# Projection-bias addition moved from the vector engine to the GpSimd engine, with the residual-add semaphores renamed to match

A Trainium2 kernel in raw Bass, reviewed for correctness before it was run.

## The reference

~~~python
import numpy as np
import jax
import jax.numpy as jnp
def _softmax(x, axis=-1):
    return jax.nn.softmax(x, axis=axis)
def _gelu(x):
    return jax.nn.gelu(x, approximate=True)
def _silu(x):
    return jax.nn.silu(x)
def _sigmoid(x):
    return jax.nn.sigmoid(x)
def _layernorm(x, axis=-1, eps=1e-05):
    m = jnp.mean(x, axis=axis, keepdims=True)
    v = jnp.var(x, axis=axis, keepdims=True)
    return (x - m) / jnp.sqrt(v + eps)
def _scatter_add(tgt, idx, src, axis=0):
    return tgt.at[idx].add(src)
def _segment_sum(src, seg, n):
    return jax.ops.segment_sum(src, seg, n)
kernel_name = 'mk_xattn_ffn_d1_seqx_r4_db7af0'
def setup_inputs(seed: int=0):
    np.random.seed(seed)
    _w = jnp.asarray
    def _rec_inputs():
        import jax
        import jax.numpy as jnp
        _rk = jax.random.key(seed)
        x = -0.0005207 + 1.001 * jax.random.normal(jax.random.fold_in(_rk, 1), (8, 256, 256), jnp.float32)
        _lenS = 256 - jax.random.randint(jax.random.fold_in(_rk, 7), (8,), 0, max(1, 256 // 4) + 1, jnp.int32)
        _lenS2 = 77 - jax.random.randint(jax.random.fold_in(_rk, 8), (8,), 0, max(1, 77 // 4) + 1, jnp.int32)
        _ctx_1024P = jax.random.normal(jax.random.fold_in(_rk, 11), (8, 16, 256), jnp.float32)
        _ctx_1024c = jax.random.dirichlet(jax.random.fold_in(_rk, 511), 0.3 * jnp.ones((16,), jnp.float32), (8, 77))
        _ctx_1024t = jnp.einsum('bsk,bkd->bsd', _ctx_1024c, _ctx_1024P)
        _ctx_1024t = _ctx_1024t * jax.lax.rsqrt(jnp.mean(jnp.square(_ctx_1024t)) + 1e-12) * 0.953939
        ctx_1024 = -1.39393e-06 + 0.999914 * (_ctx_1024t + 0.3 * jax.random.normal(jax.random.fold_in(_rk, 611), (8, 77, 256), jnp.float32))
        itok_BxS_0_1023 = jax.random.randint(jax.random.fold_in(_rk, 12), (8, 256), 0, 256, jnp.int32)
        itok_BxS2_0_2047 = jax.random.randint(jax.random.fold_in(_rk, 13), (8, 77), 0, 512, jnp.int32)
        return (x, ctx_1024, itok_BxS_0_1023, itok_BxS2_0_2047)
    x, ctx_1024, itok_BxS_0_1023, itok_BxS2_0_2047 = _rec_inputs()
    def _L0_xattn_setup():
        import jax, jax.numpy as jnp
        import numpy as np
        DIM = 256
        H = 16
        HD = DIM // H
        SCALE = HD ** (-0.5)
        LAMBDA_INIT = 0.1
        EPS = 1e-06
        def _split_heads(x, B, N):
            return x.reshape(B, N, H, HD).transpose(0, 2, 1, 3)
        key0 = jax.random.key(seed)
        ks = jax.random.split(key0, 12)
        B, Nq, Nk = (2, 256, 512)
        w = 0.02
        inp = {'query': jax.random.normal(ks[0], (B, Nq, DIM), jnp.float32), 'key': jax.random.normal(ks[1], (B, Nk, DIM), jnp.float32), 'value': jax.random.normal(ks[2], (B, Nk, DIM), jnp.float32), 'qpos': jax.random.randint(ks[3], (B, Nq), 0, Nq, jnp.int32), 'kpos': jax.random.randint(ks[4], (B, Nk), 0, Nk, jnp.int32), 'q1_w': jax.random.normal(ks[5], (DIM, DIM), jnp.float32) * w, 'q2_w': jax.random.normal(ks[6], (DIM, DIM), jnp.float32) * w, 'kv1_w': jax.random.normal(ks[7], (2 * DIM, DIM), jnp.float32) * w, 'kv2_w': jax.random.normal(ks[8], (2 * DIM, DIM), jnp.float32) * w, 'proj_w': jax.random.normal(ks[9], (DIM, DIM), jnp.float32) * w, 'proj_b': jnp.zeros((DIM,), jnp.float32), 'norm_w': jnp.ones((DIM,), jnp.float32), 'lambda_1': jnp.ones((1, H, 1, 1), jnp.float32), 'lambda_2': jnp.full((1, H, 1, 1), 1.0 - LAMBDA_INIT * (1.0 / 12.0), jnp.float32)}
        return inp
    _L0_xattn_all = _L0_xattn_setup()
    _L0_xattn_in = {k: v for k, v in _L0_xattn_all.items() if k in ('q1_w', 'q2_w', 'kv1_w', 'kv2_w', 'proj_w', 'proj_b', 'norm_w', 'lambda_1', 'lambda_2')}
    del _L0_xattn_all
    def _L0_ffn_setup():
        import jax, jax.numpy as jnp
        import numpy as np
        TOP_K = 2
        key = jax.random.key(seed)
        k1, k2, k3, k4 = jax.random.split(key, 4)
        B, S, H, I, E = (2, 512, 256, 1024, 8)
        return {'hidden_states': jax.random.normal(k1, (B, S, H), jnp.float32), 'gate_w': jax.random.normal(k2, (E, H), jnp.float32) * 0.02, 'gate_up_proj': jax.random.normal(k3, (E, 2 * I, H), jnp.float32) * 0.02, 'down_proj': jax.random.normal(k4, (E, H, I), jnp.float32) * 0.02}
    _L0_ffn_all = _L0_ffn_setup()
    _L0_ffn_in = {k: v for k, v in _L0_ffn_all.items() if k in ('gate_w', 'gate_up_proj', 'down_proj')}
    del _L0_ffn_all
    return {'x': x, 'ctx_1024': ctx_1024, 'itok_BxS_0_1023': itok_BxS_0_1023, 'itok_BxS2_0_2047': itok_BxS2_0_2047, 'L0_xattn_q1_w': _L0_xattn_in['q1_w'], 'L0_xattn_q2_w': _L0_xattn_in['q2_w'], 'L0_xattn_kv1_w': _L0_xattn_in['kv1_w'], 'L0_xattn_kv2_w': _L0_xattn_in['kv2_w'], 'L0_xattn_proj_w': _L0_xattn_in['proj_w'], 'L0_xattn_proj_b': _L0_xattn_in['proj_b'], 'L0_xattn_norm_w': _L0_xattn_in['norm_w'], 'L0_xattn_lambda_1': _L0_xattn_in['lambda_1'], 'L0_xattn_lambda_2': _L0_xattn_in['lambda_2'], 'L0_ffn_gate_w': _L0_ffn_in['gate_w'], 'L0_ffn_gate_up_proj': _L0_ffn_in['gate_up_proj'], 'L0_ffn_down_proj': _L0_ffn_in['down_proj']}
def reference(x, ctx_1024, itok_BxS_0_1023, itok_BxS2_0_2047, L0_xattn_q1_w, L0_xattn_q2_w, L0_xattn_kv1_w, L0_xattn_kv2_w, L0_xattn_proj_w, L0_xattn_proj_b, L0_xattn_norm_w, L0_xattn_lambda_1, L0_xattn_lambda_2, L0_ffn_gate_w, L0_ffn_gate_up_proj, L0_ffn_down_proj):
    import jax
    import jax.numpy as jnp
    def _L0_xattn_ref(query, key, value, qpos, kpos, q1_w, q2_w, kv1_w, kv2_w, proj_w, proj_b, norm_w, lambda_1, lambda_2):
        import jax, jax.numpy as jnp
        import numpy as np
        DIM = 256
        H = 16
        HD = DIM // H
        SCALE = HD ** (-0.5)
        LAMBDA_INIT = 0.1
        EPS = 1e-06
        def _split_heads(x, B, N):
            return x.reshape(B, N, H, HD).transpose(0, 2, 1, 3)
        B, Nq, C = query.shape
        Nk = key.shape[1]
        q1 = _split_heads(query @ q1_w.T, B, Nq)
        q2 = _split_heads(query @ q2_w.T, B, Nq)
        kv1 = (key @ kv1_w.T).reshape(B, Nk, 2, H, HD).transpose(2, 0, 3, 1, 4)
        k1, v1 = (kv1[0], kv1[1])
        kv2 = (key @ kv2_w.T).reshape(B, Nk, 2, H, HD).transpose(2, 0, 3, 1, 4)
        k2 = kv2[0]
        attn1 = jax.nn.softmax(jnp.einsum('bhqd,bhkd->bhqk', q1, k1) * SCALE, axis=-1)
        attn2 = jax.nn.softmax(jnp.einsum('bhqd,bhkd->bhqk', q2, k2) * SCALE, axis=-1)
        lambda_full = lambda_1 - lambda_2 + LAMBDA_INIT
        diff_attn = attn1 - lambda_full * attn2
        x = jnp.einsum('bhqk,bhkd->bhqd', diff_attn, v1)
        x = x.transpose(0, 2, 1, 3).reshape(B, Nq, C)
        xf = x.astype(jnp.float32)
        xf = xf * jax.lax.rsqrt(jnp.mean(xf * xf, axis=-1, keepdims=True) + EPS) * norm_w
        x = xf.astype(x.dtype)
        return x @ proj_w.T + proj_b
    def _L0_ffn_ref(hidden_states, gate_w, gate_up_proj, down_proj):
        import jax, jax.numpy as jnp
        import numpy as np
        TOP_K = 2
        B, S, H = hidden_states.shape
        E = gate_w.shape[0]
        x = hidden_states.reshape(-1, H)
        T = x.shape[0]
        probs = jax.nn.softmax(x @ gate_w.T, axis=-1)
        w, idx = jax.lax.top_k(probs, TOP_K)
        w = w / jnp.sum(w, axis=-1, keepdims=True)
        combine = jnp.zeros((T, E), x.dtype).at[jnp.arange(T)[:, None], idx].add(w)
        def step(acc, inputs):
            gup, dn, ce = inputs
            g, u = jnp.split(x @ gup.T, 2, axis=-1)
            acc = acc + ce[:, None] * (jax.nn.silu(g) * u @ dn.T)
            return (acc, None)
        out, _ = jax.lax.scan(step, jnp.zeros_like(x), (gate_up_proj, down_proj, combine.T))
        return out.reshape(B, S, H)
    x = x + _L0_xattn_ref(_layernorm(x, axis=-1), ctx_1024, ctx_1024, itok_BxS_0_1023, itok_BxS2_0_2047, L0_xattn_q1_w, L0_xattn_q2_w, L0_xattn_kv1_w, L0_xattn_kv2_w, L0_xattn_proj_w, L0_xattn_proj_b, L0_xattn_norm_w, L0_xattn_lambda_1, L0_xattn_lambda_2)
    x = x + _L0_ffn_ref(_layernorm(x, axis=-1), L0_ffn_gate_w, L0_ffn_gate_up_proj, L0_ffn_down_proj)
    return x
_drawn_inputs = setup_inputs
def setup_inputs(seed=0):
    import zlib
    import numpy as np
    out = dict(_drawn_inputs(seed))
    spreads = {'L0_xattn_proj_b': (0.0, 0.1),
     'L0_xattn_norm_w': (1.0, 0.2),
     'L0_xattn_lambda_1': (1.0, 0.2),
     'L0_xattn_lambda_2': (0.9916666746139526, 0.2)}
    factors = {'L0_xattn_q1_w': 3.952,
     'L0_xattn_q2_w': 8.0,
     'L0_xattn_kv2_w': 8.0,
     'L0_ffn_gate_w': 7.746}
    for name, (base, spread) in spreads.items():
        noise = np.random.default_rng([zlib.crc32(name.encode()), seed]).standard_normal(out[name].shape)
        drawn = base * np.exp(spread * noise) if base else spread * noise
        out[name] = jnp.asarray(drawn.astype(out[name].dtype))
    for name, factor in factors.items():
        out[name] = (out[name] * factor).astype(out[name].dtype)
    return out
~~~

## The kernel before

This version passed the check below.

Parts that the change does not touch are left out, as marked.

~~~python
from contextlib import ExitStack
import numpy as np
import concourse.bass as bass
from concourse import mybir
F32 = mybir.dt.float32
BF16 = mybir.dt.bfloat16
F16 = mybir.dt.float16
I32 = mybir.dt.int32
U32 = mybir.dt.uint32
ALU = mybir.AluOpType
ACT = mybir.ActivationFunctionType
AX = mybir.AxisListType
P = 128
B, S, D = 8, 256, 256
SK = 77
H, HD = 16, 16
E, FF = 8, 1024
T = B * S
TT = T // P
TPB = S // P
KC = D // P
FC = FF // P
CAP = 512
SUB = CAP // P
NS = (2 * T + E * (CAP - 1)) // CAP
NTP = NS * SUB
CANDS = (288, 304, 320, 352, 384, 448, CAP)
NM = (T - 1) // CANDS[0]
SCALE = HD ** -0.5
VW = HD + 1
W1N, W2N = KC * 2 * FF, FC * D
EW = 2 * (W1N + W2N)
CH = 1024
NCH = (W1N + W2N) // CH
EARLY = 4
STG = 2
ATT = [*range(EARLY * NCH), E * NCH - 2, E * NCH - 1]
LATE = [(n, half * CH // 2) for n in range(EARLY * NCH, E * NCH - 2) for half in range(2)]
LSTG = 4
UNITS = (2, 10, 1, 1, 2, 1)
NU = sum(UNITS)
FILL = [FC * s + c for s, chunks in enumerate(((3, 4, 5, 6), (3,), (1, 3, 5, 6, 7), (1, 3, 5, 6, 7), (1, 2, 3, 5, 6, 7), (1, 2, 3, 5, 6, 7))) for c in chunks]
FILL_HI = [k - 1 if k >= 2 * FC and k % FC == 1 else k for k in FILL]
JL = 4
LAST = NTP - SUB
RG = 4
def moe_attention_kernel(nc, x, ctxT, wqT, wkT, wvT, projT, proj_b, norm_w, lam1, lam2, gateT, w1, w2, out):
    ctx = ExitStack()
    with ctx:
        def sb(name, shape, dt):
            return ctx.enter_context(nc.sbuf_tensor(name, shape, dt))
        def sem(name):
            return ctx.enter_context(nc.semaphore(name))
        WE = sb("WE", [P, E, EW], BF16)
        FB = sb("FB", [P, 26624 // 2], BF16)
# ... lines 56 to 77 left out
        VWP = H * VW + 16
# ... lines 79 to 167 left out
        banks = ctx.enter_context(nc.psum_tensor("bank", [P, 8, 512], F32))
# ... lines 169 to 177 left out
        QROWS = 3 * HD + 2
        qd = [nc.dram_tensor(f"q_parts{p}", [2, QROWS, H, S], BF16, kind="Internal").ap() for p in range(2)]
        kd = nc.dram_tensor("k_parts", [2, 3 * HD, H, B * SK], BF16, kind="Internal").ap()
        xs = nc.dram_tensor("x_parts", [T + SUB * P, 2 * D], BF16, kind="Internal").ap()
        wd = nc.dram_tensor("w_parts", [P, 2 * W2N], BF16, kind="Internal").ap()
# ... lines 183 to 186 left out
        wv_in = sem("wv_in")
        smalls_in = sem("smalls_in")
        zq_out = sem("zq_out")
        pads_out = sem("pads_out")
# ... lines 191 to 213 left out
        mx_ready = sem("mx_ready")
        mneg_ready = sem("mneg_ready")
        mt_mm = sem("mt_mm")
        mT_ready = sem("mT_ready")
        m_in = sem("m_in")
        st_mm = sem("st_mm")
        p_ready = sem("p_ready")
        pv_mm = sem("pv_mm")
        ots_ready = sem("ots_ready")
        dt_mm = sem("dt_mm")
        o_ready = sem("o_ready")
        ss_ready = sem("ss_ready")
        rms_var = sem("rms_var")
        rms_ready = sem("rms_ready")
        otr_mm = sem("otr_mm")
        oT_ready = sem("oT_ready")
        pj_mm = sem("pj_mm")
        xd_in = sem("xd_in")
        xm1_ready = sem("xm1_ready")
        xm_ready = sem("xm_ready")
        ln2_stats = sem("ln2_stats")
        ln2_var = sem("ln2_var")
        ln2_rstd = sem("ln2_rstd")
        x2_ready = sem("x2_ready")
        x2h_ready = sem("x2h_ready")
        x2l_ready = sem("x2l_ready")
        x2t_mm = sem("x2t_mm")
        x2T_ready = sem("x2T_ready")
        lg_mm = sem("lg_mm")
        lg_ready = sem("lg_ready")
        w_hi = sem("w_hi")
        w_lo = sem("w_lo")
        route_d = sem("route_d")
        route_a = sem("route_a")
        route_m = sem("route_m")
        route_t = sem("route_t")
        route_w = sem("route_w")
# ... lines 251 to 288 left out
        PE_PLAN = (
            ("DT", 0, -1), ("S", 2, 0), ("SC", 2, 1), ("S", 3, 0), ("X2", 0, -2), ("SC", 3, 1), ("S", 4, 0), ("S", 5, 0), ("PV", 0, 0),
            ("OT", 0, -1), ("S", 6, 0), ("S", 7, 0), ("SC", 4, 1), ("SC", 5, 1), ("DT", 1, -1), ("PJ", 0, -1), ("SC", 6, 1), ("S", 8, 0),
            ("S", 9, 0), ("SC", 7, 1), ("PV", 1, 0), ("XT", 0, 3), ("LG", 0, -2), ("SC", 8, 1), ("SC", 9, 1), ("X2", 1, -2), ("S", 10, 0),
            ("S", 11, 0), ("SC", 10, 1), ("Q", 0, 3), ("SC", 11, 1), ("OT", 1, -1), ("S", 12, 0), ("PV", 2, 0), ("S", 13, 0), ("PJ", 1, -1),
            ("MT", 0, 1), ("S", 14, 0), ("S", 15, 0), ("LG", 1, -2), ("Q", 1, 3), ("PV", 3, 0), ("SC", 0, 2), ("S", 0, 1), ("S", 1, 1), ("SC", 1, 2))
        ACT_PLAN = (
            ("E", 1, 0), ("E", 2, 0), ("E", 3, 0), ("C2", 0, -2), ("XH", 0, -2), ("E", 4, 0), ("E", 5, 0), ("OC", 0, -1), ("E", 6, 0), ("E", 7, 0),
            ("SQ", 0, -1), ("OS", 0, 0), ("H", 2, 0), ("E", 8, 0), ("E", 9, 0), ("OS", 1, 0), ("XC", 0, 3), ("H", 0, 1), ("XH", 1, -2), ("E", 10, 0),
            ("E", 11, 0), ("SQ", 1, -1), ("C2", 1, -2), ("QH", 0, 3), ("OC", 1, -1), ("E", 12, 0), ("E", 13, 0), ("OS", 2, 0), ("MC", 0, 1),
            ("E", 14, 0), ("E", 15, 0), ("H", 1, 1), ("QH", 1, 3), ("OS", 3, 0), ("E", 0, 1))
        DVE_PLAN = (
            ("QL", 1, 2), ("MX", 0, 1), ("MX", 1, 1), ("DV", 0, -1), ("MX", 2, 1), ("MX", 3, 1), ("N2", 1, -2), ("LN", 0, 3), ("MX", 4, 1),
            ("MX", 5, 1), ("DV", 1, -1), ("MX", 6, 1), ("MX", 7, 1), ("P1", 0, -1), ("LC", 0, -2), ("MX", 8, 1), ("MX", 9, 1), ("MX", 10, 1),
            ("P2", 0, -1), ("MX", 11, 1), ("NEG", 0, 1), ("QL", 0, 3), ("XL", 0, -2), ("XL", 1, -2), ("P1", 1, -1), ("N2", 0, -1), ("P2", 1, -1),
            ("LC", 1, -2), ("LS", 0, 4))
        POOL_PLAN = (
            ("L", 9, -1), ("L", 10, -1), ("L", 11, -1), ("L", 0, 0), ("RM", 1, -2), ("L", 1, 0), ("L", 2, 0), ("R2", 0, -2), ("R2", 1, -2),
            ("L", 3, 0), ("RS", 0, 3), ("L", 4, 0), ("L", 5, 0), ("L", 6, 0), ("L", 7, 0), ("RS", 1, 3), ("RM", 0, -1), ("L", 8, 0))
        SP_PLAN = (
            ("QI", 1, 1), ("OX", 0, -3), ("OX", 1, -3), ("W", 2, 0), ("QOH", 0, 2), ("OO", 0, -2), ("XD", 0, -1), ("QOL", 0, 2), ("W", 0, 1),
            ("OO", 1, -2), ("QOH", 1, 2), ("QOL", 1, 2), ("XA", 0, 4), ("W", 1, 1), ("QI", 0, 2), ("SH", 0, 1))
        FIRST = {"XT": 3, "XC": 3, "Q": 2, "QH": 2, "QL": 2, "QOH": 2, "QOL": 2, "QI": 2, "LS": 3, "RS": 3, "LN": 3, "XA": 4, "SC": 1,
                 "MX": 1, "W": 0}
        SPLIT_FIRST = 2
        Z = TT - 4
        PE_END = (("X2", Z), ("DT", Z + 2), ("DT", Z + 3), ("X2", Z + 1), ("LG", Z), ("OT", Z + 2), ("PJ", Z + 2), ("OT", Z + 3), ("LG", Z + 1),
                  ("PJ", Z + 3), ("X2", Z + 2), ("X2", Z + 3), ("LG", Z + 2), ("LG", Z + 3))
        ACT_END = (("C2", Z), ("XH", Z), ("XH", Z + 1), ("SQ", Z + 2), ("OC", Z + 2), ("C2", Z + 1), ("SQ", Z + 3), ("OC", Z + 3), ("C2", Z + 2),
                   ("XH", Z + 2), ("C2", Z + 3), ("XH", Z + 3))
        DVE_END = (("N2", Z + 1), ("XL", Z), ("DV", Z + 2), ("DV", Z + 3), ("LC", Z), ("P1", Z + 2), ("P2", Z + 2), ("LC", Z + 1), ("P1", Z + 3),
                   ("P2", Z + 3), ("XL", Z + 1), ("N2", Z + 2), ("N2", Z + 3), ("XL", Z + 2), ("LC", Z + 2), ("XL", Z + 3), ("LC", Z + 3))
        END_BANK = {("X2", Z + 1): 0, ("LG", Z): 1, ("PJ", Z + 3): 0, ("LG", Z + 1): 4, ("OT", Z + 3): 6, ("X2", Z + 2): 5, ("LG", Z + 2): 2,
                    ("X2", Z + 3): 6, ("LG", Z + 3): 1}
        def bank_no(kind, n):
            return END_BANK.get((kind, n), {"OT": 5, "PJ": 7, "X2": 7, "LG": 5}[kind])
        def steps(plan, end=None):
# ... lines 326 to 358 left out
        def x2T_of(n):
            return oT if n == TT - 1 else x2T
        def gathered(c):
            return y_sb[c % 2].bitcast(BF16) if 2 <= c < 4 else xg[c % 2]
# ... lines 363 to 365 left out
        def _(sp):
# ... lines 367 to 378 left out
            for k in range(KC):
                sp.dma_start(pj_sb[:, k, :], projT[k * P:(k + 1) * P, :]).then_inc(smalls_in, 16)
                sp.dma_start(gate_sb[:, k, :], gateT[k * P:(k + 1) * P, :]).then_inc(smalls_in, 16)
                sp.dma_start(normw[:, k:k + 1], norm_w[k * P:(k + 1) * P, :]).then_inc(smalls_in, 16)
            load_x(1)
            sp.dma_start(bias_bc, proj_b.partition_broadcast(P)).then_inc(smalls_in, 16)
            sp.dma_start(lams[:, 0, :], lam1.partition_broadcast(P)).then_inc(smalls_in, 16)
            sp.dma_start(lams[:, 1, :], lam2.partition_broadcast(P)).then_inc(smalls_in, 16)
            def load_piece(n):
                if n >= STG:
# ... lines 389 to 473 left out
            sp.wait_ge(zero_ready, 1)
            for i in range(SUB):
                sp.dma_start(xs[T + i * P:T + (i + 1) * P, :], o_sb[:, 0, :].bitcast(BF16)).then_inc(pads_out, 16)
                sp.dma_start(out[T + i * P:T + (i + 1) * P, :], o_sb[:, 0, :]).then_inc(pads_out, 16)
            for kind, i, b in steps(SP_PLAN):
                r = b * S + i * P
                if kind == "QI":
                    queries_in(b, i)
                if kind == "QOH":
                    queries_out(b, i)
                if kind == "QOL":
                    queries_lo_out(b, i)
                if kind == "XA":
                    load_x(b)
                if kind == "SH":
                    shifts(b)
                if kind == "XD":
                    if b > 0:
                        sp.wait_ge(xm1_ready, TPB * b)
                    sp.dma_start(xd, x[b * S:(b + 1) * S, :].rearrange("(t p) n -> p t n", p=P)).then_inc(xd_in, 16)
                if kind == "OO":
                    sp.wait_ge(xm_ready, TPB * b + i + 1)
                    sp.dma_start(out[r:r + P, :], xmid[:, i, :]).then_inc(xm_out[i], 16)
                if kind == "XD" and b == B - 1:
                    for j in range(LSTG):
                        load_late(j)
                if kind == "OX":
                    sp.wait_ge(x2l_ready, TPB * b + i + 1)
                    sp.dma_start(xs[r:r + P, :], x2s[:, i].rearrange("p s n -> p (s n)")).then_inc(x2_out[i], 16)
                if kind == "W" and piece_of(b, i) is not None and piece_of(b, i) >= SPLIT_FIRST + STG:
                    load_piece(piece_of(b, i))
            for n in range(EARLY * NCH, len(ATT)):
                park_piece(n)
            def turn_tile(s, i):
                c = SUB * s + i
                sp.wait_ge(xg_in[c % 2], 16 * (c // 2))
                if s >= 2:
# ... lines 511 to 519 left out
            for s in range(NS - 1):
                for half in range(2):
                    if s == E - 2 and half == 1:
                        park_in()
                    for i in range(2):
                        turn_tile(s + 1, 2 * half + i)
                    for j in range(NU, len(LATE)):
                        if FC * s + (0, 3)[half] <= due[j] < FC * s + (3, FC)[half]:
                            load_late(j)
        @block.gpsimd
        def _(pool):
            pool_count = [0]
            def step(ins, n=pool_count):
                ins.then_inc(pool_step, 1)
                n[0] += 1
                pool.wait_ge(pool_step, n[0])
            step(nc.gpsimd.memset(identf[:, :], 0.0))
            nc.gpsimd.affine_select(out=identf[:, :], in_=identf[:, :], compare_op=ALU.not_equal, fill=1.0, base=0,
                                    pattern=[[-1, P]], channel_multiplier=1).then_inc(const_ready, 1)
            step(nc.gpsimd.memset(negh, -0.5))
            def lo_part(n, quarter):
                hi, lo = parts(n)
                c = slice(quarter * CH // 4, (quarter + 1) * CH // 4)
                pool.wait_ge(w_hi, n + 1)
                nc.gpsimd.tensor_tensor(lo[:, c], stage[n % STG][:, c], hi[:, c], ALU.subtract).then_inc(w_lo, 1)
            def routing_constants():
                pool.wait_ge(v_ready, B)
                pool.wait_ge(kd_out, 16 * 6)
                step(nc.gpsimd.memset(r_ones, 1.0))
                nc.gpsimd.iota(r_rank, [[0, TT], [-1, E]], base=E, channel_multiplier=0, allow_small_or_imprecise_dtypes=True).then_inc(rconst_ready, 1)
                nc.gpsimd.iota(r_iota, [[1, P]], base=0, channel_multiplier=0, allow_small_or_imprecise_dtypes=True).then_inc(rconst_ready, 1)
                nc.gpsimd.iota(r_tok, [[P, TT]], base=1, channel_multiplier=1, allow_small_or_imprecise_dtypes=True).then_inc(rconst_ready, 1)
                nc.gpsimd.iota(r_pad.rearrange("p (s i) -> p s i", i=SUB), [[0, NS], [P, SUB]], base=T + 1, channel_multiplier=1, allow_small_or_imprecise_dtypes=True).then_inc(rconst_ready, 1)
                nc.gpsimd.affine_select(out=r_before, in_=r_ones, compare_op=ALU.is_gt, fill=0.0, base=0,
                                        pattern=[[1, P]], channel_multiplier=-1).then_inc(rconst_ready, 1)
                for j, size in enumerate(CANDS):
                    nc.gpsimd.iota(r_multiple[:, j, :], [[size, NM]], base=size, channel_multiplier=0, allow_small_or_imprecise_dtypes=True).then_inc(rconst_ready, 1)
                nc.gpsimd.memset(r_one8, 1.0).then_inc(rconst_ready, 1)
                step(nc.gpsimd.memset(r_reset.rearrange("p e t -> p (e t)"), 1.0))
                nc.gpsimd.memset(r_reset[:, :, 0:1], 0.0).then_inc(rconst_ready, 1)
            def add_epsilon(w, t, src, src_sem, k, mul, eps, done):
                pool.wait_ge(src_sem, k + 1)
                nc.gpsimd.tensor_scalar(veps[:, w, t:t + 1], src, mul, eps, ALU.mult, ALU.add).then_inc(done, 1)
            def inverse_root(w, t, src_sem, k, done):
                pool.wait_ge(src_sem, k + 1)
                nc.gpsimd.tensor_tensor(rstd[:, w, t:t + 1], veps[:, w, t:t + 1], negh[:, 0:1], ALU.pow).then_inc(done, 1)
            def ln1(b):
                for t in range(TPB):
                    add_epsilon(0, t, mv[:, 0, t, 1:2], ln1_stats, TPB * b + t, 1.0, 1e-5, ln1_var)
                    inverse_root(0, t, ln1_var, TPB * b + t, ln1_rstd)
            ln1(0)
            pool.wait_ge(xn_ready, TPB)
            nc.gpsimd.memset(qst[1].rearrange("p h q -> p (h q)").bitcast(F32), 0.0).then_inc(stack1_ready, 1)
            step(nc.gpsimd.memset(kst[1].rearrange("p h n -> p (h n)").bitcast(F32), 0.0))
            nc.gpsimd.memset(kst[1][32:64, :, 0:SK], 1.0).then_inc(stack1_ready, 1)
            nc.gpsimd.memset(kst[1][96:128, :, SK:2 * SK], 1.0).then_inc(stack1_ready, 1)
            pool.wait_ge(stack1_ready, 3)
            ln1(1)
            ln1(2)
            for n in range(SPLIT_FIRST):
                for quarter in range(4):
                    lo_part(n, quarter)
            routing_constants()
            for kind, i, b in steps(POOL_PLAN):
                if kind == "RS":
                    add_epsilon(0, i, mv[:, 0, i, 1:2], ln1_stats, TPB * b + i, 1.0, 1e-5, ln1_var)
                    inverse_root(0, i, ln1_var, TPB * b + i, ln1_rstd)
                if kind == "RM":
                    add_epsilon(2, i, sumsq[:, i:i + 1], ss_ready, TPB * b + i, 1.0 / D, 1e-6, rms_var)
                    inverse_root(2, i, rms_var, TPB * b + i, rms_ready)
                if kind == "R2":
                    add_epsilon(1, i, mv[:, 1, i, 1:2], ln2_stats, TPB * b + i, 1.0, 1e-5, ln2_var)
                    inverse_root(1, i, ln2_var, TPB * b + i, ln2_rstd)
                if kind == "L" and piece_of(b, i // 4) is not None:
                    lo_part(piece_of(b, i // 4), i % 4)
            for i in range(TPB):
                pool.wait_ge(xm_out[i], 16 * B)
                pool.wait_ge(x2_out[i], 16 * B)
            pool.wait_ge(idx_ready, 1)
            def gather(c):
                if c in (4, 5):
                    pool.wait_ge(xgt_mm, c - 3)
                if c >= 6:
                    pool.wait_ge(xg_turned[c % 2], 16 * (c // 2 - 2))
                pool.indirect_dma_start(out=gathered(c), out_offset=None, in_=xs,
                                        in_offset=bass.IndirectOffsetOnAxis(ap=slot_tok[:, c:c + 1].bitcast(U32), axis=0),
                                        ).then_inc((xg_first if 2 <= c < 4 else xg_in)[c % 2], 16)
            def scatter(c):
                pool.wait_ge(y_ready, c + 1)
                if c >= SUB and c % SUB == 0:
                    for p in range(2):
                        pool.wait_ge(y_out[p], 8 * c)
                pool.indirect_dma_start(out=out, out_offset=bass.IndirectOffsetOnAxis(ap=slot_tok[:, c:c + 1].bitcast(U32), axis=0),
                                        in_=result_tile(c), in_offset=None, compute_op=ALU.add).then_inc(y_out[c % 2], 16)
            for c in range(SUB + 2):
                gather(c)
# ... lines 616 to 630 left out
            for p in range(2):
                pool.wait_ge(y_out[p], 8 * NTP)
        @block.scalar
        def _(act):
# ... lines 635 to 671 left out
            def oT_copy(n):
                act.wait_ge(otr_mm, n + 1)
                if n > 0:
                    act.wait_ge(pj_mm, n)
                nc.scalar.activation(oT, bank[bank_no("OT", n)][:, 0:KC * P], ACT.Copy).then_inc(oT_ready, 1)
            def x2_hi(b, i):
                act.wait_ge(x2_ready, TPB * b + i + 1)
# ... lines 679 to 681 left out
            def x2T_copy(n):
                act.wait_ge(x2t_mm, n + 1)
                if n == TT - 1:
                    act.wait_ge(pj_mm, TT)
                elif n > 0:
                    act.wait_ge(lg_mm, n)
                nc.scalar.activation(x2T_of(n), bank[bank_no("X2", n)][:, 0:KC * P], ACT.Copy).then_inc(x2T_ready, 1)
            xnT_copy(0)
            for m in range(4):
# ... lines 691 to 777 left out
        def _(dve):
# ... lines 779 to 845 left out
            q_lo(1, 1)
            dve.wait_ge(smalls_in, 16 * 9)
            for k in range(KC):
                nc.vector.tensor_scalar(pj_sb[:, k, :], pj_sb[:, k, :], normw[:, k:k + 1], None, ALU.mult).then_inc(pj_ready, 1)
            step(nc.vector.tensor_tensor(lams[:, 2, :], lams[:, 1, :], lams[:, 0, :], ALU.subtract))
            step(nc.vector.tensor_scalar(lams[:, 2, :], lams[:, 2, :], -0.1, None, ALU.add))
            ln1_stats_of(2)
            ln1_norm(2)
            for g in range(12):
                maxima(0, g)
            for kind, i, b in steps(DVE_PLAN, DVE_END):
# ... lines 857 to 865 left out
                if kind == "NEG":
                    negate(b)
                if kind == "DV":
                    if n == 0:
                        dve.wait_ge(pads_out, 32 * SUB)
                    dve.wait_ge(dt_mm, n + 1)
                    u = banks[:, 2:4, :] if n == TT - 1 else banks[:, 5:7, :]
                    u = u.rearrange("p a (h d) -> p a h d", h=H)
                    step(nc.vector.reciprocal(rc, u[:, :, :, HD]))
                    step(nc.vector.tensor_tensor(rc[:, 1, :], rc[:, 1, :], lams[:, 2, :], ALU.mult))
                    if n - 1 > 0:
                        dve.wait_ge(pj_mm, n - 1)
                    step(nc.vector.tensor_tensor(o_ab[:, i].rearrange("p a (h d) -> p a h d", h=H), u[:, :, :, 0:HD],
                                                 rc.unsqueeze(3).broadcast_to([P, 2, H, HD]), ALU.mult))
                    nc.vector.tensor_tensor(o_sb[:, i, :], o_ab[:, i, 0, :], o_ab[:, i, 1, :], ALU.add).then_inc(o_ready, 1)
                if kind == "P1":
                    dve.wait_ge(pj_mm, n + 1)
                    dve.wait_ge(rms_ready, n + 1)
                    dve.wait_ge(xd_in, 16 * (b + 1))
                    if b > 0:
                        dve.wait_ge(xm_out[i], 16 * b)
                    nc.vector.scalar_tensor_tensor(out=xmid[:, i, :], in0=bank[bank_no("PJ", n)][:, 0:D], scalar=rstd[:, 2, i:i + 1], in1=xd[:, i, :],
                                                   op0=ALU.mult, op1=ALU.add).then_inc(xm1_ready, 1)
                if kind == "P2":
                    dve.wait_ge(xm1_ready, n + 1)
                    nc.vector.tensor_tensor(xmid[:, i, :], xmid[:, i, :], bias_bc, ALU.add).then_inc(xm_ready, 1)
                    dve.wait_ge(xm_ready, n + 1)
                    step(nc.vector.bn_stats(bn[:, 1, i, :], xmid[:, i, :]))
                    nc.vector.bn_aggr(mv[:, 1, i, :], bn[:, 1, i, :]).then_inc(ln2_stats, 1)
                if kind == "N2":
                    dve.wait_ge(ln2_rstd, n + 1)
                    if b > 0:
                        dve.wait_ge(x2t_mm, TPB * (b - 1) + i + 1)
                        dve.wait_ge(x2l_ready, TPB * (b - 1) + i + 1)
                    nc.vector.tensor_scalar(x2[:, i, :], xmid[:, i, :], mv[:, 1, i, 0:1], rstd[:, 1, i:i + 1],
                                            ALU.subtract, ALU.mult).then_inc(x2_ready, 1)
                if kind == "XL":
                    dve.wait_ge(x2h_ready, n + 1)
                    nc.vector.tensor_tensor(x2s[:, i, 1, :], x2[:, i, :], x2s[:, i, 0, :], ALU.subtract).then_inc(x2l_ready, 1)
                if kind == "LC":
                    if n == TT - 5:
                        dve.wait_ge(kd_out, 16 * 6)
                        dve.wait_ge(v_ready, B)
                        nc.vector.tensor_scalar(nident, identf[:, :], -1.0, None, ALU.mult).then_inc(neg_ready, 1)
# ... lines 910 to 914 left out
                    dve.wait_ge(lg_mm, n + 1)
                    nc.vector.tensor_copy(logits[:, n, :], bank[bank_no("LG", n)][:, 0:E]).then_inc(lg_ready, 1)
            def bc(v, n):
                return v.unsqueeze(2).broadcast_to([P, v.shape[1], n])
# ... lines 919 to 921 left out
            for c, m in ((0, r_m1), (1, r_m2)):
# ... lines 923 to 929 left out
                if c == 0:
                    step(nc.vector.scalar_tensor_tensor(out=r_two, in0=r_oh[0], scalar=-3.0e38, in1=logits, op0=ALU.mult, op1=ALU.add))
                    prev = r_two
            nc.vector.tensor_tensor(r_mask.rearrange("p e t -> p t e"), r_oh[0], r_oh[1], ALU.add).then_inc(route_m, 1)
            dve.wait_ge(route_a, 1)
            step(nc.vector.tensor_scalar(r_w[:, 0:TT], r_exp, 1.0, None, ALU.add))
            step(nc.vector.reciprocal(r_w[:, 0:TT], r_w[:, 0:TT]))
            step(nc.vector.tensor_tensor(r_w[:, TT:2 * TT], r_exp, r_w[:, 0:TT], ALU.mult))
# ... lines 938 to 941 left out
            step(nc.vector.tensor_copy(flat(r_tot), bank[1][:, 0:P]))
            step(nc.vector.tensor_tensor_scan(flat(r_inc), flat(r_reset), flat(r_tot), 0.0, ALU.mult, ALU.add))
            step(nc.vector.tensor_tensor(flat(r_slot), flat(r_inc), flat(r_tot), ALU.subtract))
            step(nc.vector.tensor_tensor(flat(r_slot), flat(r_slot), bank[0][:, 0:P], ALU.add))
            J = len(CANDS)
            step(nc.vector.tensor_tensor(r_over, r_inc[:, :, TT - 1].unsqueeze(1).unsqueeze(3).broadcast_to([P, J, E, NM]),
                                         r_multiple.unsqueeze(2).broadcast_to([P, J, E, NM]), ALU.is_gt))
            step(nc.vector.tensor_reduce(r_extra, r_over, AX.X, ALU.add))
            step(nc.vector.tensor_reduce(r_fits, r_extra, AX.X, ALU.add))
            step(nc.vector.tensor_scalar(r_fits, r_fits, float(NS - E), None, ALU.is_le))
            step(nc.vector.tensor_tensor(r_extra, r_extra, bc(r_fits, E), ALU.mult))
            step(nc.vector.tensor_reduce(r_nt, r_extra.rearrange("p j e -> p e j"), AX.X, ALU.max))
            step(nc.vector.tensor_scalar(r_nt, r_nt, 1.0, None, ALU.add))
            step(nc.vector.tensor_tensor_scan(r_end, r_one8, r_nt, 0.0, ALU.mult, ALU.add))
            step(nc.vector.reciprocal(r_inv, r_nt))
            step(nc.vector.tensor_tensor(r_inv, r_inc[:, :, TT - 1], r_inv, ALU.mult))
            step(nc.vector.tensor_scalar(r_sizei, r_inv, 1.0, float(CAP), ALU.add, ALU.min))
            step(nc.vector.tensor_copy(r_size, r_sizei))
            step(nc.vector.reciprocal(r_inv, r_size))
            step(nc.vector.tensor_tensor(r_start, r_end, r_nt, ALU.subtract))
            step(nc.vector.tensor_scalar(r_base, r_start, float(CAP), None, ALU.mult))
            step(nc.vector.tensor_scalar(r_gap, r_size, -1.0, float(CAP), ALU.mult, ALU.add))
            step(nc.vector.scalar_tensor_tensor(out=r_part, in0=r_slot, scalar=0.25, in1=bc(r_inv, TT), op0=ALU.add, op1=ALU.mult))
            step(nc.vector.tensor_scalar(r_parti, r_part, -0.5, None, ALU.add))
            step(nc.vector.tensor_tensor(r_part, r_parti, bc(r_gap, TT), ALU.mult))
            step(nc.vector.tensor_tensor(r_slot, r_slot, bc(r_base, TT), ALU.add))
            step(nc.vector.tensor_tensor(r_slot, r_slot, r_part, ALU.add))
            for c in range(2):
                step(nc.vector.tensor_tensor(r_key, r_oh[c], r_slot.rearrange("p e t -> p t e"), ALU.mult))
                step(nc.vector.tensor_reduce(r_sl[:, c * TT:(c + 1) * TT], r_key, AX.X, ALU.add))
            step(nc.vector.tensor_copy(r_sli, r_sl))
            step(nc.vector.tensor_single_scalar(r_tilei, r_sli, 7, ALU.arith_shift_right))
# ... lines 974 to 978 left out
            for q in range(RG):
                G = 2 * TT // JL // RG
# ... lines 981 to 988 left out
            step(nc.vector.scalar_tensor_tensor(out=r_free, in0=toks, scalar=0.0, in1=r_pad, op0=ALU.is_equal, op1=ALU.mult))
            nc.vector.scalar_tensor_tensor(out=slot_tok[:, :], in0=toks, scalar=-1.0, in1=r_free, op0=ALU.add, op1=ALU.add).then_inc(idx_ready, 1)
            for q in range(RG):
                g = slice(q * G, (q + 1) * G)
# ... lines 993 to 996 left out
            step(nc.vector.tensor_tensor(r_past, slot_no, every(r_end), ALU.is_ge))
            step(nc.vector.tensor_reduce(r_exf, r_past, AX.X, ALU.add))
            step(nc.vector.tensor_scalar(slot_at[:, 0:NS], r_exf[0:1, :], float(E - 1), float(EW), ALU.min, ALU.mult))
            step(nc.vector.tensor_tensor(r_here, slot_no, every(r_start), ALU.is_ge))
            step(nc.vector.tensor_tensor(r_here, r_here, r_past, ALU.subtract))
            step(nc.vector.tensor_tensor(r_last, r_start, r_size, ALU.mult))
            step(nc.vector.tensor_tensor(r_last, r_last, r_inc[:, :, TT - 1], ALU.add))
            step(nc.vector.tensor_tensor(r_left, slot_no, every(r_size), ALU.mult))
            step(nc.vector.tensor_tensor(r_left, every(r_last), r_left, ALU.subtract))
# ... lines 1006 to 1010 left out
            step(nc.vector.tensor_copy(r_tab.rearrange("p k n -> p (k n)"), bank[1][:, 0:2 * NTP]))
            nc.vector.tensor_tensor(slot_w[:, :], r_tab[:, 0, :], r_tab[:, 1, :], ALU.add).then_inc(w_ready, 1)
            for i in (1, 3):
                dve.wait_ge(xgt_mm, i + 1)
# ... lines 1015 to 1062 left out
        def _(pe):
# ... lines 1064 to 1070 left out
            def transposed_x(b):
                pe.wait_ge(xn_ready, TPB * (b + 1))
                A = bank_for(6, xnT_ready, b + 1)
# ... lines 1074 to 1077 left out
            def queries(b, a):
                pe.wait_ge(wq_in, 16 * KC)
                pe.wait_ge(xnT_ready, b + 1)
                A = bank_for(6 + a, ql_ready, 2 * b + a + 1)
# ... lines 1082 to 1100 left out
            def transposed_max(b):
                pe.wait_ge(mneg_ready, b + 1)
                A = bank_for(6, mT_ready, b + 1)
# ... lines 1104 to 1128 left out
            def heads_to_tokens(n, i):
                pe.wait_ge(ots_ready, 4 * (n // TPB) + 4)
                for a in range(2):
                    A = bank_for((2 if n == TT - 1 else 5) + a, o_ready, n + 1)
# ... lines 1133 to 1136 left out
            def turned(src, src_sem, n, done, bank_no, taken_by):
                pe.wait_ge(src_sem, n + 1)
                A = bank_for(bank_no, taken_by, n + 1)
# ... lines 1140 to 1142 left out
            def product(src, src_sem, n, weights, width, done, bank_no, taken_by):
                pe.wait_ge(src_sem, n + 1)
                A = bank_for(bank_no, taken_by, n + 1)
# ... lines 1146 to 1176 left out
            pe.wait_ge(pj_ready, 2)
            pe.wait_ge(smalls_in, 16 * 9)
            for g in range(12):
                scores_for_max(0, g)
# ... lines 1181 to 1195 left out
            for kind, i, b in steps(PE_PLAN, PE_END):
                n = TPB * b + i
                if (kind, n) == PE_END[0]:
                    taken.update({0: (mx_ready, 12 * B), 1: (mx_ready, 12 * B), 2: (p_ready, H * B), 3: (p_ready, H * B), 4: (ots_ready, 4 * B)})
                if kind == "S":
                    scores(b, i)
                if kind == "PV":
                    weighted_values(b, i)
                if kind == "XT":
                    transposed_x(b)
                if kind == "Q":
                    queries(b, i)
                if kind == "SC":
                    scores_for_max(b, i)
                if kind == "MT":
                    transposed_max(b)
                if kind == "DT":
                    heads_to_tokens(n, i)
                if kind == "OT":
                    turned(o_sb[:, i, :], o_ready, n, otr_mm, bank_no(kind, n), oT_ready)
                if kind == "PJ":
                    product(oT, oT_ready, n, pj_sb, D, pj_mm, bank_no(kind, n), xm1_ready)
                if kind == "X2":
                    turned(x2[:, i, :], x2_ready, n, x2t_mm, bank_no(kind, n), x2T_ready)
                if kind == "LG":
                    product(x2T_of(n), x2T_ready, n, gate_sb, E, lg_mm, bank_no(kind, n), lg_ready)
            differences(UNITS[0])
            pe.wait_ge(route_m, 1)
            mask = r_mask.rearrange("p e t -> p (e t)")
            nc.tensor.matmul(bank[0][:, 0:P], r_before, mask, start=True, stop=True)
            nc.tensor.matmul(bank[1][:, 0:P], r_ones, mask, start=True, stop=True).then_inc(route_mm, 1)
            differences(UNITS[1])
            for j in range(2 * TT):
                if j == TT:
                    differences(UNITS[2])
                if j % (2 * TT // RG) == 0:
                    pe.wait_ge(route_t, 2 * (j // (2 * TT // RG) + 1))
                g, o = j // JL, j % JL
                ins = nc.tensor.matmul(bank[2][:, 0:NTP], oneh[:, g, :, o], rtab[:, g, 0, :, o], start=(j == 0), stop=(j == 2 * TT - 1))
            ins.then_inc(route_mm, 1)
# ... lines 1236 to 1245 left out
            def turned_rows(i):
                pe.wait_ge((xg_in if i < 2 else xg_first)[i % 2], 16)
                A = first_bank[i][:, 0:2 * P].bitcast(BF16)
                for c in range(4):
                    ins = nc.tensor.transpose(A[:, c * P:(c + 1) * P], gathered(i)[:, c * P:(c + 1) * P], ident[:, :])
                ins.then_inc(xgt_mm, 1)
            clamped = "the vector engine bounds the table by min and max before it stores it"
            def slot_table():
                _, v = nc.values_load_multi_w_load_instructions(slot_at[0:1, :], engines=[pe.engine], min_val=0, max_val=(E - 1) * EW,
# ... lines 1255 to 1283 left out
            def down(s, c, at):
                k = FC * s + c
                pe.wait_ge(lo_ready, k + 1)
                for kc in range(KC):
                    before = KC * s + kc - 3
                    if c == 0 and before >= 0:
                        pe.wait_ge(yT_ready[before % KC], before // KC + 1)
                    to = y_bank(s, kc)[:, :].shape_from_register(long[s % 2])
                    for wpart, part in ((0, 0), (0, 1), (1, 0)):
                        o = 2 * W1N + wpart * W2N + c * D + kc * P
                        first = c == 0 and wpart == 0 and part == 0
                        last = c == FC - 1 and wpart == 1
                        ins = nc.tensor.matmul(to, wf[:, bass.ds(at + o, P)], hT[k % 3][:, part, :].shape_from_register(long[s % 2]),
                                               start=first, stop=last, skip_group_check=True)
# ... lines 1298 to 1319 left out
            for s in range(NS):
                for c in range(FC):
# ... lines 1322 to 1324 left out
                    elif s > 0:
                        down(s - 1, FC - 2 + c, at[s - 1])
                    if c == 3 and s > 0:
                        turned_result(s - 1, 0)
                    if c == (6 if s < NS - 1 else 5) and s > 0:
# ... lines 1330 to 1336 left out
_SHAPES = {"x": (T, D), "ctxT": (D, B * SK), "wqT": (D, 2 * D), "wkT": (D, 2 * D), "wvT": (D, D), "projT": (D, D),
           "proj_b": (D,), "norm_w": (D, 1), "lam1": (H,), "lam2": (H,), "gateT": (D, E), "w1": (E, P, W1N), "w2": (E, P, W2N)}
def kernel(**inputs):
# ... lines 1340 to 1362 left out
    args = [nc.dram_tensor(n, shape, F32, kind="ExternalInput").ap() for n, shape in _SHAPES.items()]
    out = nc.dram_tensor("out", (T + SUB * P, D), F32, kind="ExternalOutput").ap()
# ... lines 1365 to 1368 left out
~~~

## The change

The change takes one full-width add per token tile off the vector engine. GpSimd adds `bias_bc` into the residual tile `xd` ahead of time in a new plan step "XB" and signals `xb_ready`. The vector engine's "P1" then produces the finished `xmid` in one `scalar_tensor_tensor` and raises `xm_ready` itself, so "P2" keeps only the layer-norm statistics. The waits that guarded `xd` and the projection bank move from `xm1_ready` to `xm_ready`.

~~~diff
--- before.py
+++ after.py
@@ -228,9 +228,9 @@
         otr_mm = sem("otr_mm")
         oT_ready = sem("oT_ready")
         pj_mm = sem("pj_mm")
         xd_in = sem("xd_in")
-        xm1_ready = sem("xm1_ready")
+        xb_ready = sem("xb_ready")
         xm_ready = sem("xm_ready")
         ln2_stats = sem("ln2_stats")
         ln2_var = sem("ln2_var")
         ln2_rstd = sem("ln2_rstd")
@@ -303,9 +303,9 @@
             ("P2", 0, -1), ("MX", 11, 1), ("NEG", 0, 1), ("QL", 0, 3), ("XL", 0, -2), ("XL", 1, -2), ("P1", 1, -1), ("N2", 0, -1), ("P2", 1, -1),
             ("LC", 1, -2), ("LS", 0, 4))
         POOL_PLAN = (
             ("L", 9, -1), ("L", 10, -1), ("L", 11, -1), ("L", 0, 0), ("RM", 1, -2), ("L", 1, 0), ("L", 2, 0), ("R2", 0, -2), ("R2", 1, -2),
-            ("L", 3, 0), ("RS", 0, 3), ("L", 4, 0), ("L", 5, 0), ("L", 6, 0), ("L", 7, 0), ("RS", 1, 3), ("RM", 0, -1), ("L", 8, 0))
+            ("XB", 0, -1), ("XB", 1, -1), ("L", 3, 0), ("RS", 0, 3), ("L", 4, 0), ("L", 5, 0), ("L", 6, 0), ("L", 7, 0), ("RS", 1, 3), ("RM", 0, -1), ("L", 8, 0))
         SP_PLAN = (
             ("QI", 1, 1), ("OX", 0, -3), ("OX", 1, -3), ("W", 2, 0), ("QOH", 0, 2), ("OO", 0, -2), ("XD", 0, -1), ("QOL", 0, 2), ("W", 0, 1),
             ("OO", 1, -2), ("QOH", 1, 2), ("QOL", 1, 2), ("XA", 0, 4), ("W", 1, 1), ("QI", 0, 2), ("SH", 0, 1))
         FIRST = {"XT": 3, "XC": 3, "Q": 2, "QH": 2, "QL": 2, "QOH": 2, "QOL": 2, "QI": 2, "LS": 3, "RS": 3, "LN": 3, "XA": 4, "SC": 1,
@@ -488,9 +488,9 @@
                 if kind == "SH":
                     shifts(b)
                 if kind == "XD":
                     if b > 0:
-                        sp.wait_ge(xm1_ready, TPB * b)
+                        sp.wait_ge(xm_ready, TPB * b)
                     sp.dma_start(xd, x[b * S:(b + 1) * S, :].rearrange("(t p) n -> p t n", p=P)).then_inc(xd_in, 16)
                 if kind == "OO":
                     sp.wait_ge(xm_ready, TPB * b + i + 1)
                     sp.dma_start(out[r:r + P, :], xmid[:, i, :]).then_inc(xm_out[i], 16)
@@ -586,8 +586,14 @@
                     inverse_root(0, i, ln1_var, TPB * b + i, ln1_rstd)
                 if kind == "RM":
                     add_epsilon(2, i, sumsq[:, i:i + 1], ss_ready, TPB * b + i, 1.0 / D, 1e-6, rms_var)
                     inverse_root(2, i, rms_var, TPB * b + i, rms_ready)
+                if kind == "XB":
+                    if b == 0 and i == 0:
+                        pool.wait_ge(smalls_in, 16 * 9)
+                    if i == 0:
+                        pool.wait_ge(xd_in, 16 * (b + 1))
+                    nc.gpsimd.tensor_tensor(xd[:, i, :], xd[:, i, :], bias_bc, ALU.add).then_inc(xb_ready, 1)
                 if kind == "R2":
                     add_epsilon(1, i, mv[:, 1, i, 1:2], ln2_stats, TPB * b + i, 1.0, 1e-5, ln2_var)
                     inverse_root(1, i, ln2_var, TPB * b + i, ln2_rstd)
                 if kind == "L" and piece_of(b, i // 4) is not None:
@@ -880,16 +886,14 @@
                     nc.vector.tensor_tensor(o_sb[:, i, :], o_ab[:, i, 0, :], o_ab[:, i, 1, :], ALU.add).then_inc(o_ready, 1)
                 if kind == "P1":
                     dve.wait_ge(pj_mm, n + 1)
                     dve.wait_ge(rms_ready, n + 1)
-                    dve.wait_ge(xd_in, 16 * (b + 1))
+                    dve.wait_ge(xb_ready, n + 1)
                     if b > 0:
                         dve.wait_ge(xm_out[i], 16 * b)
                     nc.vector.scalar_tensor_tensor(out=xmid[:, i, :], in0=bank[bank_no("PJ", n)][:, 0:D], scalar=rstd[:, 2, i:i + 1], in1=xd[:, i, :],
-                                                   op0=ALU.mult, op1=ALU.add).then_inc(xm1_ready, 1)
+                                                   op0=ALU.mult, op1=ALU.add).then_inc(xm_ready, 1)
                 if kind == "P2":
-                    dve.wait_ge(xm1_ready, n + 1)
-                    nc.vector.tensor_tensor(xmid[:, i, :], xmid[:, i, :], bias_bc, ALU.add).then_inc(xm_ready, 1)
                     dve.wait_ge(xm_ready, n + 1)
                     step(nc.vector.bn_stats(bn[:, 1, i, :], xmid[:, i, :]))
                     nc.vector.bn_aggr(mv[:, 1, i, :], bn[:, 1, i, :]).then_inc(ln2_stats, 1)
                 if kind == "N2":
@@ -1213,9 +1217,9 @@
                     heads_to_tokens(n, i)
                 if kind == "OT":
                     turned(o_sb[:, i, :], o_ready, n, otr_mm, bank_no(kind, n), oT_ready)
                 if kind == "PJ":
-                    product(oT, oT_ready, n, pj_sb, D, pj_mm, bank_no(kind, n), xm1_ready)
+                    product(oT, oT_ready, n, pj_sb, D, pj_mm, bank_no(kind, n), xm_ready)
                 if kind == "X2":
                     turned(x2[:, i, :], x2_ready, n, x2t_mm, bank_no(kind, n), x2T_ready)
                 if kind == "LG":
                     product(x2T_of(n), x2T_ready, n, gate_sb, E, lg_mm, bank_no(kind, n), lg_ready)
~~~

## The check

The check is the build for the chip, then a run in the instruction-level simulator with its race detector on. The run must end, and the outputs must be finite and agree with the reference within bounds. The ways it can end:

A. it passes
B. a data race: two accesses to the same memory (SBUF, PSUM or DRAM) that nothing orders, a PSUM bank conflict among them
C. a semaphore race: a wait that different increments can meet, or an increment or clear that is not ordered with a wait and can change what the wait sees
D. deadlock or hang: instructions wait on each other for ever, whether the build finds the cycle, the simulator stops, or the run times out
E. NaN or inf turns up in an output or on the way
F. wrong values: finite, but they differ from the reference by more than the check allows
G. a read of memory that was never written or still holds another tile's data, or an access out of bounds
H. the build refuses the kernel: no space, an operand or instruction that the hardware rules do not allow, or a check of the builder such as low-precision accumulation
I. the chip stops the program with an error

## The review, before the run

**Data ordering around `xd`.** The load writes `xd`, Pool updates it in place, and P1 reads it.
- XB(0) waits `xd_in, 16 * (b + 1)`. XB(1) follows in the same queue and the DMA covers both tiles.
- P1 waits `xb_ready, n + 1`. XB runs in the order n = 0, 1, 2, …, so the count names the right tile.
- The next load waits `xm_ready, TPB * b`, so both P1 reads of the previous batch are complete. Safe.

**`bias_bc`.** It is read after `smalls_in, 16 * 9`. There are 3·KC + 3 = 9 loads. Safe.

**`xmid`.** P1 still waits `xm_out[i], 16 * b` before overwriting. The store (OO) and P2 wait `xm_ready`, which now means the final value. Each tile gives one increment, 16 in all. Safe.

**PSUM.** The PJ bank is released by `xm_ready`, raised by P1, the only reader of the PJ product. Safe.

**Numerics.** `proj·rstd + (x + bias)` only reassociates the fp32 sum. Shapes and dtypes match, and XB touches only SBUF, so Pool may run it.

**Queue order, the least trusted place.** XB makes Pool wait on an SP load for the first time inside this plan. SP in turn waits on Pool before it issues that load.

In round r:
- Pool runs `L9..L11` (batch r-1), `L0`, `RM`, `L1`, `L2`, `R2`, `R2`, then XB(0, r-1), XB(1, r-1), and only then `("L", 3, 0)`.
- SP runs `QI`, `OX`, `OX`, then `("W", 2, 0)`, `QOH`, `OO`, and only then `("XD", 0, -1)`.

Piece numbering: `ATT` has 4·6 + 2 = 26 pieces. `SPLIT_FIRST` = 2 are split before the plan, which leaves 24, or three for each of 8 batches. So `piece_of(b, i)` must be 2 + 3b + i.

`load_piece(n)` refills `stage[n % STG]` with STG = 2. Its wait line is not shown. It cannot safely refill before all four `lo_part` quarters of piece n-2 have read `stage[n % STG][:, c]`. With one `w_lo` increment per quarter, it needs `w_lo` ≥ 4(n-1).

Round 1 with numbers:
- SP reaches W(2, 1), which is piece 7. It needs piece 5 fully split, so `w_lo` ≥ 24.
- Pool has split pieces 0 to 4 (20 increments) and quarters 0, 1, 2 of piece 5 through `L0`, `L1`, `L2`. `w_lo` stands at 23.
- RM and R2 have negative batches in this round and are skipped. Pool reaches XB(0, 0) and waits `xd_in` ≥ 16.
- The first `xd` load is XD(0, 0) in SP round 1, behind W(2, 1) in SP's queue.
- The 24th `w_lo` comes from `L3`, behind XB in Pool's queue.

SP waits for `L3`, which waits for XB, which waits for XD, which waits for SP. No other instruction raises `w_lo` or `xd_in`, so the cycle is closed. DVE then stops at P1 on `xb_ready`, and the rest follows.

The old code had no such cycle. DVE did the `xd_in` wait, and nothing Pool ran before `L3` in round r needed XD of round r: R2 handled batch r-2, whose XD was issued in SP round r-1. Putting XB after `L3`, or XD ahead of W(2, 0), would break this cycle.

**Remaining doubt.** `steps`, `piece_of` and the body of `load_piece` are hidden. The `FIRST` table and the piece count both fit the round numbering used here. A leftover `xm1_ready` in a hidden line would stop the build, but every visible use was replaced.

Chances: A 7%, B 2%, C 1%, D 86%, E 0.5%, F 1%, G 0.5%, H 2%, I 0%.

Forecast: D.

## The result

The version deadlocked.

~~~text
DeadlockException: Deadlock detected!
simulate(): machine quiescent with 38 timeline(s) still parked — deadlock:
  core 0 I-1847: parked on SemWait { wait: SyncWait { sync_type: semaphore, id: 204, ant_name: Some("stage_in1"), wait_mode: sem_ge_imm, wait_value: Some(64), wait_reg: None }, receive_overhead_ns: 8 }
  core 0 I-1849: parked on DeviceAcquire { device: Engine { engine: Activation, component: WAIT_STAGE }, role: OTHER, parts: DeviceParts { mask: 65535, mode: 0 } }
  core 0 I-196: parked on SemWait { wait: SyncWait { sync_type: semaphore, id: 162, ant_name: Some("w_lo"), wait_mode: sem_ge_imm, wait_value: Some(24), wait_reg: None }, receive_overhead_ns: 0 }
  core 0 I-3650: parked on SemWait { wait: SyncWait { sync_type: semaphore, id: 122, ant_name: Some("ln1_rstd"), wait_mode: sem_ge_imm, wait_value: Some(9), wait_reg: None }, receive_overhead_ns: 11 }
  core 0 I-5565: parked on DeviceAcquire { device: Engine { engine: PE, component: WAIT_STAGE }, role: OTHER, parts: DeviceParts { mask: 65535, mode: 0 } }
  core 0 I-5565: parked on SemWait { wait: SyncWait { sync_type: semaphore, id: 131, ant_name: Some("mx_ready"), wait_mode: sem_ge_imm, wait_value: Some(29), wait_reg: None }, receive_overhead_ns: 29 }
  core 0 I-5566: parked on DeviceAcquire { device: Engine { engine: PE, component: WAIT_STAGE }, role: OTHER, parts: DeviceParts { mask: 65535, mode: 0 } }
  core 0 I-5567: parked on DeviceAcquire { device: Engine { engine: PE, component: WAIT_STAGE }, role: OTHER, parts: DeviceParts { mask: 65535, mode: 0 } }
  core 0 I-5569: parked on DeviceAcquire { device: Engine { engine: PE, component: WAIT_STAGE }, role: OTHER, parts: DeviceParts { mask: 65535, mode: 0 } }
  core 0 I-5570: parked on DeviceAcquire { device: Engine { engine: PE, component: WAIT_STAGE }, role: OTHER, parts: DeviceParts { mask: 65535, mode: 0 } }
  core 0 I-5572: parked on DeviceAcquire { device: Engine { engine: PE, component: WAIT_STAGE }, role: OTHER, parts: DeviceParts { mask: 65535, mode: 0 } }
  core 0 I-5573: parked on DeviceAcquire { device: Engine { engine: PE, component: WAIT_STAGE }, role: OTHER, parts: DeviceParts { mask: 65535, mode: 0 } }
  core 0 I-5575: parked on DeviceAcquire { device: Engine { engine: PE, component: WAIT_STAGE }, role: OTHER, parts: DeviceParts { mask: 65535, mode: 0 } }
  core 0 I-844: parked on SemWait { wait: SyncWait { sync_type: semaphore, id: 148, ant_name: Some("xd_in"), wait_mode: sem_ge_imm, wait_value: Some(16), wait_reg: None }, receive_overhead_ns: 35 }
  core 0
~~~

## The repair

A later version passed the same check. Against the failing version:

~~~diff
--- before.py
+++ after.py
@@ -298,19 +298,19 @@
             ("E", 11, 0), ("SQ", 1, -1), ("C2", 1, -2), ("QH", 0, 3), ("OC", 1, -1), ("E", 12, 0), ("E", 13, 0), ("OS", 2, 0), ("MC", 0, 1),
             ("E", 14, 0), ("E", 15, 0), ("H", 1, 1), ("QH", 1, 3), ("OS", 3, 0), ("E", 0, 1))
         DVE_PLAN = (
             ("QL", 1, 2), ("MX", 0, 1), ("MX", 1, 1), ("DV", 0, -1), ("MX", 2, 1), ("MX", 3, 1), ("N2", 1, -2), ("LN", 0, 3), ("MX", 4, 1),
             ("MX", 5, 1), ("DV", 1, -1), ("MX", 6, 1), ("MX", 7, 1), ("P1", 0, -1), ("LC", 0, -2), ("MX", 8, 1), ("MX", 9, 1), ("MX", 10, 1),
             ("P2", 0, -1), ("MX", 11, 1), ("NEG", 0, 1), ("QL", 0, 3), ("XL", 0, -2), ("XL", 1, -2), ("P1", 1, -1), ("N2", 0, -1), ("P2", 1, -1),
             ("LC", 1, -2), ("LS", 0, 4))
         POOL_PLAN = (
             ("L", 9, -1), ("L", 10, -1), ("L", 11, -1), ("L", 0, 0), ("RM", 1, -2), ("L", 1, 0), ("L", 2, 0), ("R2", 0, -2), ("R2", 1, -2),
-            ("XB", 0, -1), ("XB", 1, -1), ("L", 3, 0), ("RS", 0, 3), ("L", 4, 0), ("L", 5, 0), ("L", 6, 0), ("L", 7, 0), ("RS", 1, 3), ("RM", 0, -1), ("L", 8, 0))
+            ("L", 3, 0), ("XB", 0, -1), ("XB", 1, -1), ("RS", 0, 3), ("L", 4, 0), ("L", 5, 0), ("L", 6, 0), ("L", 7, 0), ("RS", 1, 3), ("RM", 0, -1), ("L", 8, 0))
         SP_PLAN = (
             ("QI", 1, 1), ("OX", 0, -3), ("OX", 1, -3), ("W", 2, 0), ("QOH", 0, 2), ("OO", 0, -2), ("XD", 0, -1), ("QOL", 0, 2), ("W", 0, 1),
             ("OO", 1, -2), ("QOH", 1, 2), ("QOL", 1, 2), ("XA", 0, 4), ("W", 1, 1), ("QI", 0, 2), ("SH", 0, 1))
         FIRST = {"XT": 3, "XC": 3, "Q": 2, "QH": 2, "QL": 2, "QOH": 2, "QOL": 2, "QI": 2, "LS": 3, "RS": 3, "LN": 3, "XA": 4, "SC": 1,
                  "MX": 1, "W": 0}
         SPLIT_FIRST = 2
         Z = TT - 4
         PE_END = (("X2", Z), ("DT", Z + 2), ("DT", Z + 3), ("X2", Z + 1), ("LG", Z), ("OT", Z + 2), ("PJ", Z + 2), ("OT", Z + 3), ("LG", Z + 1),
                   ("PJ", Z + 3), ("X2", Z + 2), ("X2", Z + 3), ("LG", Z + 2), ("LG", Z + 3))
~~~

## Why

**The lines.** Two orders in two queues close a cycle.

- In `POOL_PLAN` the change puts `("XB", 0, -1), ("XB", 1, -1)` directly before `("L", 3, 0)`. The first of these executes `pool.wait_ge(xd_in, 16 * (b + 1))`.
- In `SP_PLAN`, unchanged, `("W", 2, 0)` comes before `("XD", 0, -1)`, the step that loads `xd` and raises `xd_in`.

**The arithmetic.** Each `lo_part` quarter raises `w_lo` by one.

- Before the plan, `SPLIT_FIRST` = 2 pieces give 8.
- Round 0 runs `L0` to `L8`, giving 17. XB belongs to batch -1 there and does not run.
- Round 1 runs `L9` to `L11` for batch 0, giving 20, then `L0`, `L1`, `L2` for batch 1, giving 23. The RM and R2 steps ahead of XB have negative batches.
- Pool then meets XB(0, 0) and waits for `xd_in` ≥ 16. `L3`, the 24th increment, stands behind it.

In SP's round 1, W(2, 1) is piece 7. Its staging buffer is free once pieces 0 to 5 are split, that is at `w_lo` = 24. XD(0, 0) stands behind it. Each queue holds, behind its own wait, the step that the other needs.

**The message fits.**
- `xd_in` waits for 16 and `w_lo` for 24: the two halves of the cycle.
- `ln1_rstd` waits for 9. `ln1(0)` to `ln1(2)` give 6 and round 0's RS pair gives 8. The ninth is round 1's `("RS", 0, 3)`, behind XB in Pool's queue. DVE needs it at `("LN", 0, 3)`.
- `mx_ready` waits for 29. Batches 0 and 1 give 24 and four MX steps of round 1 give 28. The fifth, `("MX", 4, 1)`, follows LN in `DVE_PLAN`.
- `stage_in1` waits for 64, which fits piece 7, the fourth piece in stage buffer 1, if each load adds 16.

The last three are consequences of the cycle.

**The repair.** One line changes: `("L", 3, 0)` moves ahead of the two XB steps. Before `L0` of round r, `w_lo` stands at 8 + 12r. After `L3` it is 12(r + 1), exactly what piece 3r + 4 needs, being the piece that W(2, r) loads. SP can then go past W(2, r) to XD, and Pool's wait is met. Three quarters would always be one short, so the position matters in each round where that W loads a piece and XB runs.

This is a cure: it removes the dependency cycle and leaves every wait in place. The repaired version passed the check with the rest of the change intact. So the bias moved into `xd`, the switch from `xm1_ready` to `xm_ready`, and the new P1 and P2 are not at fault. Moving XD ahead of `("W", 2, 0)` might also break the cycle, but that is not run.

**Not settled.** The message does not name the engines of the `w_lo` and `xd_in` waiters, and its list of 38 timelines is cut off. The bodies of `load_piece`, `piece_of` and `steps` are left out. The assignment of the `w_lo` wait to SP's `load_piece` rests on the value 24 matching the plan's count.

## On a chip

It would hang on a chip too: each engine works through its own instruction stream, and neither Pool nor SP could reach the step that the other waits for. The Trainium skill's "Debugging Trainium Hangs" gives an unsatisfiable set of semaphore waits as a first cause of kernel hangs. The rest follows from the code, and no chip run is shown.

## The review in hindsight

The review was right. The deciding step was to write the two plans side by side and count `w_lo`: "`w_lo` stands at 23", with "The 24th `w_lo` comes from `L3`, behind XB in Pool's queue." The tool's waits for 24 and 16 are the two values it named.

It has one real flaw: "DVE then stops at P1 on `xb_ready`" is wrong. In `DVE_PLAN`, `("LN", 0, 3)` stands before `("P1", 0, -1)`, and in round 1 it needs the ninth `ln1_rstd`. That comes from `("RS", 0, 3)`, which is behind XB in Pool's queue. The message shows waits for `ln1_rstd` ≥ 9 and `mx_ready` ≥ 29, which fits a DVE that stopped at LN before it reached P1. Following RS through `POOL_PLAN` would have shown this. It does not alter the cycle or the letter.

"XB makes Pool wait on an SP load for the first time inside this plan" holds only for direct waits in the lines printed. Pool already waited on `w_hi` and `ln1_stats`, which, as far as the printed lines tell, other engines raise after loads.

## What to carry to other kernels

When work moves to another engine, its waits move with it. List what stands behind the new wait in that engine's queue, and check whether the engine that must satisfy the wait needs any of it first, directly or through other engines. In a plan of interleaved steps, count the semaphore at the exact position of the new step and compare it with the wait values of the other queue: here one position decided between 23 and 24. Data ordering around the moved buffer can be complete while the queue order still deadlocks.
